# A change to a kernel

A Trainium2 kernel in Tile for eight cores. Each change is traced through the code before it is run; then its result is given, and at the end why.

## The inputs

From the reference program:

~~~python
kernel_name = 'mk_macaron_d1_jaxref_r2_50e679'
~~~

The reference program's inputs, by name, type and shape, before any split over the cores:

~~~text
L0_attn_x: bfloat16 [4, 4096, 512]
L0_attn_qkv_w: bfloat16 [1536, 512]
L0_attn_qkv_b: bfloat16 [1536]
L0_attn_rpb: bfloat16 [16, 25]
L0_attn_proj_w: bfloat16 [512, 512]
L0_attn_proj_b: bfloat16 [512]
L0_ffn_weight: bfloat16 [512, 512]
L0_ffn_bias: bfloat16 [512]
~~~

## The kernel

This version passes the check below.

~~~python
import concourse.bass as bass
from concourse import mybir
from concourse.libnrt import PhysicalAddress, get_dma_mask_from_physical, logical_to_physical_core_id
from concourse.masks import make_identity
A = mybir.AluOpType
F32 = mybir.dt.float32
BF = mybir.dt.bfloat16
I16 = mybir.dt.int16
ET = mybir.EngineType
ACT = mybir.ActivationFunctionType
AX = mybir.AxisListType.X
NTOK = 16384
OWN = 2048
HALO = 6
LOC = OWN + 2 * HALO
QH = 52
QP = 2 * QH
NB = 10
NBC = 6
KPAD = 2092
QPAD = NB * 2 * QP
SCALE = 32 ** -0.5
EPS = 1e-5
def input_shard_spec():
    return {}
def kernel(tc, ins, outs):
    nc = tc.nc
    xin = ins["L0_attn_x"].rearrange("b l d -> (b l) d")
    wqkv, bqkv = ins["L0_attn_qkv_w"], ins["L0_attn_qkv_b"]
    rpb, wp, bp = ins["L0_attn_rpb"], ins["L0_attn_proj_w"], ins["L0_attn_proj_b"]
    wf, bf = ins["L0_ffn_weight"], ins["L0_ffn_bias"]
    out = outs[0].rearrange("b l d -> (b l) d")
    pid = nc.partition_id()
    import contextlib
    with contextlib.ExitStack() as es:
        ec = es.enter_context
        const = ec(tc.sbuf_pool(name="const", bufs=1))
        big = ec(tc.sbuf_pool(name="big", bufs=1))
        wk = ec(tc.sbuf_pool(name="wk", bufs=2))
        wa = ec(tc.sbuf_pool(name="wa", bufs=3))
        sm = ec(tc.sbuf_pool(name="sm", bufs=6))
        cp = ec(tc.sbuf_pool(name="cp", bufs=2))
        xld = ec(tc.sbuf_pool(name="xld", bufs=4))
        pmm = ec(tc.psum_pool(name="pmm", bufs=2))
        ptr = ec(tc.psum_pool(name="ptr", bufs=2))
        psS = ec(tc.psum_pool(name="psS", bufs=2))
        pso = ec(tc.psum_pool(name="pso", bufs=2))
        def perm_view(ap):
            return ap.rearrange("p (b j) -> p j b", b=16)
        def jb(ap):
            return ap.rearrange("p (j b) -> p j b", b=16)
        ec(tc.manual_schedule(engines={ET.Pool}))
        gath = nc.dram_tensor("gath", [8, 8, 128, 1024], BF)
        wfn = cp.tile([128, 4, 512], BF, name="wn")
        for rt in range(4):
            nc.sync.dma_start(out=wfn[:, rt, :], in_=wf[:, :].rearrange("(b j) i -> j b i", j=32)[8 * rt:8 * rt + 8])
        xcur = {}
        def load_x(g):
            t = xld.tile([128, 2, 512], BF, name="xs")
            nc.sync.dma_start(out=t[:], in_=xin[bass.ds(pid * OWN + 256 * g, 256), :].rearrange("(p t) d -> p t d", t=2))
            xcur[g] = t
        load_x(0)
        xh = big.tile([12, 512], BF, name="xh")
        nc.sync.dma_start(out=xh[0:6, :], in_=xin[bass.ds((pid + 7) % 8 * OWN + (OWN - 6), 6), :])
        nc.sync.dma_start(out=xh[6:12, :], in_=xin[bass.ds((pid + 1) % 8 * OWN, 6), :])
        load_x(1)
        load_x(2)
        wqn = {}
        def load_wq(c):
            t = cp.tile([128, 4, 512], BF, name="wn")
            nc.scalar.dma_start(out=t[:], in_=wqkv[512 * c:512 * c + 512, :].rearrange("(t p) d -> p t d", p=128))
            wqn[c] = t
        load_wq(0)
        bq = const.tile([128, 12], BF, name="bq")
        nc.scalar.dma_start(out=bq[:], in_=bqkv[:].rearrange("(t p) -> p t", p=128))
        rp = const.tile([16, 25], BF, name="rp")
        nc.scalar.dma_start(out=rp[:], in_=rpb[:, :])
        brow = const.tile([128, 2, 512], BF, name="brow")
        nc.scalar.dma_start(out=brow[:, 0, :], in_=bf[:].unsqueeze(0).broadcast_to([128, 512]))
        nc.scalar.dma_start(out=brow[:, 1, :], in_=bp[:].unsqueeze(0).broadcast_to([128, 512]))
        ident = const.tile([128, 128], BF, name="ident")
        make_identity(nc, ident[:])
        mhalf = const.tile([128, 1], F32, name="mhalf")
        nc.vector.memset(mhalf[:], -0.5)
        bqf = const.tile([128, 12], F32, name="bqf")
        nc.vector.tensor_copy(bqf[:], bq[:])
        hb = const.tile([128, 512], BF, name="hb")
        xnT = big.tile([128, 4, KPAD], BF, name="xnT")
        QT = big.tile([128, 4, QPAD], BF, name="QT")
        KT = big.tile([128, 4, KPAD], BF, name="KT")
        aT = QT
        x1 = big.tile([128, 16, 512], BF, name="x1")
        x1h = big.tile([128, 512], BF, name="x1h")
        nc.gpsimd.memset(xnT[:, :, LOC:KPAD], 0.0)
        nc.gpsimd.memset(QT[:, :, OWN:QPAD], 0.0)
        nc.gpsimd.memset(KT[:, :, LOC:KPAD], 0.0)
        NV = 3
        vbuf = []
        for i in range(NV):
            vb = big.tile([128, 16, 33], BF, name=f"vb{i}")
            nc.gpsimd.memset(vb[:, :, 32:33], 1.0)
            vbuf.append(vb)
        NE = 6
        ebuf = []
        en = [0]
        for i in range(NE):
            eb = big.tile([128, 428], BF, name=f"eb{i}")
            nc.gpsimd.memset(eb[:, 416:428], 1.0)
            ebuf.append(eb)
        tmid = big.tile([128, 4, 4, QH], BF, name="tmid")
        tfull = big.tile([128, 4, 4, 6], BF, name="tfull")
        tfirst = big.tile([128, 4, 4, QH], BF, name="tfirst")
        tlast = big.tile([128, 4, 4, QH], BF, name="tlast")
        def tables():
            N = 128
            scr = [nc.dram_tensor(f"scr{k}", [16, 64, N], BF) for k in range(2)]
            er = const.tile([16, 2, N], BF, name="er")
            nc.vector.memset(er[:], 0.0)
            exr = const.tile([16, 25], BF, name="exr")
            nc.scalar.activation(exr[:], rp[:], ACT.Exp)
            rev = const.tile([16, 25], BF, name="rev")
            for idx in range(25):
                nc.vector.tensor_copy(rev[:, 24 - idx:25 - idx], exr[:, idx:idx + 1])
            nc.vector.tensor_copy(er[:, 0, 0:1], rev[:, 18:19])
            nc.vector.tensor_copy(er[:, 0, N - 12:N], rev[:, 6:18])
            nc.vector.tensor_copy(er[:, 1, 0:7], rev[:, 18:25])
            nc.vector.tensor_copy(er[:, 1, N - 18:N], rev[:, 0:18])
            for k in range(2):
                nc.scalar.dma_start(out=scr[k][:, :, :], in_=er[:, k, :].unsqueeze(1).broadcast_to([16, 64, N]))
            def toep(s, i0, n, j):
                flat = s[:, :, :].rearrange("h a n -> h (a n)")
                v = flat[:, 0:64 * (N - 1)].rearrange("h (p m) -> p h m", m=N - 1)
                return v[:, :, i0:i0 + n].rearrange("p (r j) m -> p r j m", j=4)[:, :, j, :]
            for j in range(4):
                for half in range(2):
                    nc.sync.dma_start(out=tmid[64 * half:64 * half + 64, j, :, :], in_=toep(scr[0], 0, QH, j))
                    nc.sync.dma_start(out=tfull[64 * half:64 * half + 64, j, :, :], in_=toep(scr[1], 14 * half, 6, j))
            pm = const.tile([128, 1], F32, name="pm")
            nc.gpsimd.memset(pm[:], 1.0)
            def keep(p0, lo, hi):
                nc.gpsimd.affine_select(out=pm[p0:p0 + 64, :], in_=pm[p0:p0 + 64, :], pattern=[[0, 1]], compare_op=A.is_ge,
                                        fill=0.0, base=-lo, channel_multiplier=1)
                nc.gpsimd.affine_select(out=pm[p0:p0 + 64, :], in_=pm[p0:p0 + 64, :], pattern=[[0, 1]], compare_op=A.is_ge,
                                        fill=0.0, base=hi, channel_multiplier=-1)
            keep(0, 6, 18)
            keep(64, 13, 25)
            return pm
        def tables2(pm):
            var = big.tile([128, 2, 16, 6], BF, name="var")
            nc.vector.tensor_scalar(var[:, 0, :, :], tfull[:].rearrange("p j r i -> p (j r) i"), pm[:, 0:1], None, A.mult)
            for half, i0 in ((0, 0), (1, 14)):
                nc.vector.tensor_copy(var[64 * half:64 * half + 64, 1, :, :],
                                      tmid[64 * half:64 * half + 64].rearrange("p j r i -> p (j r) i")[:, :, i0:i0 + 6])
            sel = big.tile([128, 16, 6], BF, name="sel")
            nc.sync.dma_start(out=sel[0:64, :, :], in_=var[0:64, bass.ds(pid % 2, 1), :, :].rearrange("p o c i -> p (o c) i"))
            nc.sync.dma_start(out=sel[64:128, :, :], in_=var[64:128, bass.ds((pid + 1) % 2, 1), :, :].rearrange("p o c i -> p (o c) i"))
            nc.vector.tensor_copy(tfirst[:], tmid[:])
            nc.vector.tensor_copy(tlast[:], tmid[:])
            nc.vector.tensor_copy(tfirst[0:64].rearrange("p j r i -> p (j r) i")[:, :, 0:6], sel[0:64, :, :])
            nc.vector.tensor_copy(tlast[64:128].rearrange("p j r i -> p (j r) i")[:, :, 14:20], sel[64:128, :, :])
        def quant(st, y, P, G, rstd=None, post=1.0, veng=None):
            veng = veng or nc.gpsimd
            ab = (wk if st else wa).tile([128, 2, 512], BF, name=f"ab{st}")
            yv = y[0:P, 0:G, :]
            amt = sm.tile([128, 2, 16], F32, name="am")
            am = amt[0:P, 0:G, :]
            nc.vector.tensor_reduce(am, yv.rearrange("p g (j b) -> p g b j", b=16), AX, A.max, apply_absolute_value=True)
            yield
            a = sm.tile([128, 2, 16], F32, name="a")
            av = a[0:P, 0:G, :]
            nc.vector.tensor_scalar(av, am, 1.0 / 7.5, 1e-30, A.mult, A.max)
            rf = sm.tile([128, 2, 16], F32, name="rf")
            nc.vector.reciprocal(rf[0:P, 0:G, :], av)
            d = sm.tile([128, 2, 16], BF, name="d")
            nc.vector.tensor_copy(d[0:P, 0:G, :], rf[0:P, 0:G, :])
            sb = sm.tile([128, 2, 16], BF, name="sb")
            sbv = sb[0:P, 0:G, :]
            yield
            v = wa.tile([128, 2, 512], BF, name=f"v{st}")
            for g in range(G):
                veng.tensor_tensor(jb(v[0:P, g, :]), jb(y[0:P, g, :]),
                                        d[0:P, g, :].unsqueeze(1).broadcast_to([P, 32, 16]), A.mult)
            yield
            if rstd is not None:
                s = sm.tile([128, 2, 16], F32, name="s")
                nc.gpsimd.tensor_tensor(s[0:P, 0:G, :], am, rstd[0:P, 0:G].unsqueeze(2).broadcast_to([P, G, 16]), A.mult)
                nc.gpsimd.tensor_scalar(sbv, s[0:P, 0:G, :], 1e-30, None, A.max)
            else:
                nc.gpsimd.tensor_scalar(sbv, av, post, None, A.mult)
            vv = v[0:P, 0:G, :]
            Mv = ab[0:P, 0:G, :]
            nc.vector.tensor_scalar(Mv.bitcast(I16), vv.bitcast(I16), 0x7f80, 0x40, A.bitwise_and, A.bitwise_or)
            nc.vector.tensor_scalar(Mv, Mv, 1.5, 16.0, A.max, A.mult)
            yield
            nc.vector.tensor_tensor(vv, vv, Mv, A.add)
            nc.vector.tensor_tensor(vv, vv, Mv, A.subtract)
            yield
            xd = v
            for g in range(G):
                nc.vector.tensor_tensor(jb(xd[0:P, g, :]), jb(v[0:P, g, :]),
                                        sb[0:P, g, :].unsqueeze(1).broadcast_to([P, 32, 16]), A.mult)
            yield
            return xd
        def run(*gens):
            live = [g for g in gens if g is not None]
            while live:
                for g in list(live):
                    try:
                        next(g)
                    except StopIteration:
                        live.remove(g)
        wfT = const.tile([128, 4, 512], BF, name="wfT")
        wqT = const.tile([128, 4, 1536], BF, name="wqT")
        wpT = const.tile([128, 4, 512], BF, name="wpT")
        def prep_wf(g):
            y = wk.tile([128, 2, 512], BF, name="y1")
            for u in range(2):
                nc.scalar.copy(jb(y[:, u, :]), perm_view(wfn[:, 2 * g + u, :]))
            yield
            wd = yield from quant(1, y, 128, 2, None, post=0.5, veng=nc.vector)
            for u in range(2):
                ps = ptr.tile([128, 4, 128], BF, name="tr")
                for k in range(4):
                    nc.tensor.transpose(ps[:, k, :], wd[:, u, 128 * k:128 * k + 128], ident[:])
                nc.scalar.copy(wfT[:, :, 128 * (2 * g + u):128 * (2 * g + u) + 128], ps[:])
                yield
        def prep_wq(c):
            if c:
                load_wq(c)
            for rt in range(4 * c, 4 * c + 4):
                src = wk.tile([128, 512], BF, name="wpm")
                nc.scalar.copy(jb(src[:]), perm_view(wqn[c][:, rt % 4, :]))
                ps = ptr.tile([128, 4, 128], BF, name="tr")
                for k in range(4):
                    nc.tensor.transpose(ps[:, k, :], src[:, 128 * k:128 * k + 128], ident[:])
                nc.scalar.copy(wqT[:, :, 128 * rt:128 * rt + 128], ps[:])
                yield
        bpe = const.tile([128, 512], BF, name="bpe")
        def prep_wp():
            wpn = cp.tile([128, 4, 512], BF, name="wn")
            for rt in range(4):
                nc.scalar.dma_start(out=wpn[:, rt, :], in_=wp[:, :].rearrange("(b j) i -> j b i", j=32)[8 * rt:8 * rt + 8])
            for rt in range(4):
                ps = ptr.tile([128, 4, 128], BF, name="tr")
                for k in range(4):
                    nc.tensor.transpose(ps[:, k, :], wpn[:, rt, 128 * k:128 * k + 128], ident[:])
                nc.scalar.copy(wpT[:, :, 128 * rt:128 * rt + 128], ps[:])
                yield
            bvb = wk.tile([128, 4, 128], BF, name="bvb")
            nc.gpsimd.tensor_copy(bvb[:], bq[:, 8:12].unsqueeze(2).broadcast_to([128, 4, 128]))
            ps = pmm.tile([128, 512], F32, name="mm")
            for k in range(4):
                nc.tensor.matmul(ps[:], lhsT=bvb[:, k, :], rhs=wpT[:, k, :], start=(k == 0), stop=(k == 3))
            nc.vector.tensor_tensor(jb(bpe[:]), jb(ps[:]), perm_view(brow[:, 1, :]), A.add)
            yield
        def rstd_from(vals, P, G, scale, eps):
            with tc.high_priority(offset=400):
                ve = sm.tile([128, 2], F32, name="ve")
                nc.gpsimd.tensor_scalar(ve[0:P, 0:G], vals, scale, eps, A.mult, A.add)
                rs = sm.tile([128, 2], F32, name="rs")
                nc.gpsimd.tensor_tensor(rs[0:P, 0:G], ve[0:P, 0:G], mhalf[0:P, 0:1].broadcast_to([P, G]), A.pow)
            return rs
        Q2 = 7.5 * 7.5
        def ffn_mm(st, xd, P, G):
            ps = ptr.tile([128, 4, 2, 128], BF, name="tr")
            for g in range(G):
                for k in range(4):
                    nc.tensor.transpose(ps[:, k, g, 0:P], xd[0:P, g, 128 * k:128 * k + 128], ident[0:P, 0:P])
            xT = wk.tile([128, 4, 2, 128], BF, name=f"xT{st}")
            with tc.high_priority(offset=300):
                nc.scalar.copy(xT[:, :, 0:G, 0:P], ps[:, :, 0:G, 0:P])
            yield
            for g in range(G):
                po = pmm.tile([128, 512], F32, name="mm")
                for k in range(4):
                    nc.tensor.matmul(po[0:P, :], lhsT=xT[:, k, g, 0:P], rhs=wfT[:, k, :], start=(k == 0), stop=(k == 3))
                yield g, po
        res = {}
        def A1(g, veng=None):
            halo = g < 0
            P, G = (12, 1) if halo else (128, 2)
            def src(u):
                return xh[:, :] if halo else xcur[g][:, u, :]
            mv = sm.tile([128, 2, 2], F32, name="mv")
            y = wa.tile([128, 2, 512], BF, name="y0")
            nm = sm.tile([128, 2], F32, name="nm")
            for u in range(G):
                st = sm.tile([128, 6], F32, name="st")
                nc.vector.bn_stats(st[0:P, :], src(u))
                nc.vector.bn_aggr(mv[0:P, u, :], st[0:P, :])
            nc.vector.tensor_scalar(nm[0:P, 0:G], mv[0:P, 0:G, 0], -1.0, None, A.mult)
            yield
            for u in range(G):
                nc.scalar.activation(jb(y[0:P, u, :]), perm_view(src(u)), ACT.Identity, bias=nm[0:P, u:u + 1])
            rs = rstd_from(mv[0:P, 0:G, 1], P, G, Q2, Q2 * EPS)
            yield
            xd = yield from quant(0, y, P, G, rs, veng=veng)
            res["A", g] = (xd, src)
        def A2(g):
            halo = g < 0
            P, G = (12, 1) if halo else (128, 2)
            xd, src = res.pop(("A", g))
            xb = wa.tile([128, 2, 512], BF, name="xb")
            for u in range(G):
                with tc.high_priority(offset=-300):
                    nc.gpsimd.tensor_tensor(jb(xb[0:P, u, :]), perm_view(src(u)), jb(hb[0:P, :]), A.add)
            sums = sm.tile([128, 2], F32, name="sums")
            ssq = sm.tile([128, 2], F32, name="ssq")
            nm2 = sm.tile([128, 2], F32, name="nm2")
            dsts = [x1h[0:P, :]] if halo else [x1[:, 2 * g + u, :] for u in range(G)]
            for it in ffn_mm(0, xd, P, G):
                if it is None:
                    yield
                    continue
                u, po = it
                with tc.high_priority(offset=300):
                    nc.vector.scalar_tensor_tensor(dsts[u], po[0:P, :], 1.0, xb[0:P, u, :], A.mult, A.add, accum_out=sums[0:P, u:u + 1])
                yield
            nc.vector.tensor_scalar(nm2[0:P, 0:G], sums[0:P, 0:G], -1.0 / 512, None, A.mult)
            for u in range(G):
                jk = wk.tile([128, 512], BF, name="jk")
                nc.scalar.activation(jk[0:P, :], dsts[u], ACT.Square, bias=nm2[0:P, u:u + 1], accum_out=ssq[0:P, u:u + 1])
            yield
            rs2 = rstd_from(ssq[0:P, 0:G], P, G, 1.0 / 512, EPS)
            yield
            xn = wk.tile([128, 2, 512], BF, name="xn")
            for u in range(G):
                with tc.high_priority(offset=300):
                    nc.vector.tensor_scalar(xn[0:P, u, :], dsts[u], nm2[0:P, u:u + 1], rs2[0:P, u:u + 1], A.add, A.mult)
            yield
            res["X", g] = (xn, dsts)
        def A3(g):
            halo = g < 0
            P, G = (12, 1) if halo else (128, 2)
            xn, dsts = res.pop(("X", g))
            ps = ptr.tile([128, 4, 2, 128], BF, name="tr")
            for u in range(G):
                for k in range(4):
                    nc.tensor.transpose(ps[:, k, u, 0:P], xn[0:P, u, 128 * k:128 * k + 128], ident[0:P, 0:P])
            if halo:
                nc.scalar.copy(xnT[:, :, 0:6], ps[:, :, 0, 0:6])
                nc.scalar.copy(xnT[:, :, OWN + 6:OWN + 12], ps[:, :, 0, 6:12])
            else:
                c = 6 + 256 * g
                with tc.high_priority(offset=300):
                    nc.scalar.copy(xnT[:, :, c:c + 256].rearrange("q k (p u) -> q k p u", u=2), ps[:].rearrange("q k u p -> q k p u"))
                for u in range(G):
                    with tc.high_priority(offset=-300):
                        nc.gpsimd.tensor_tensor(dsts[u], dsts[u], bpe[:], A.add)
            yield
        def B(g):
            c0, n = 6 + 256 * g, 256
            for r2 in range(2):
                ps = pmm.tile([128, 2, 256], F32, name="mm")
                for rr in range(2):
                    r = 2 * r2 + rr
                    for k in range(4):
                        nc.tensor.matmul(ps[:, rr, :], lhsT=wqT[:, k, 128 * r:128 * r + 128], rhs=xnT[:, k, c0:c0 + n],
                                         start=(k == 0), stop=(k == 3))
                for rr in range(2):
                    r = 2 * r2 + rr
                    with tc.high_priority(offset=300):
                        nc.scalar.activation(QT[:, r, c0 - 6:c0 - 6 + n], ps[:, rr, :], ACT.Identity, bias=bqf[:, r:r + 1])
                yield
                ps = pmm.tile([128, 2, 256], F32, name="mm")
                for rr in range(2):
                    r = 4 + 2 * r2 + rr
                    for k in range(4):
                        nc.tensor.matmul(ps[:, rr, :], lhsT=wqT[:, k, 128 * r:128 * r + 128], rhs=xnT[:, k, c0:c0 + n],
                                         start=(k == 0), stop=(k == 3))
                with tc.high_priority(offset=300):
                    nc.scalar.copy(KT[:, 2 * r2:2 * r2 + 2, c0:c0 + n], ps[:])
                yield
        def Bhalo():
            ps = pmm.tile([128, 4, 2, 6], F32, name="mm")
            for r in range(4):
                for e, c0 in enumerate((0, OWN + 6)):
                    for k in range(4):
                        nc.tensor.matmul(ps[:, r, e, :], lhsT=wqT[:, k, 512 + 128 * r:512 + 128 * r + 128],
                                         rhs=xnT[:, k, c0:c0 + 6], start=(k == 0), stop=(k == 3))
            for e, c0 in enumerate((0, OWN + 6)):
                nc.scalar.copy(KT[:, :, c0:c0 + 6], ps[:, :, e, :])
            yield
        def C(b):
            Es = []
            vbs = []
            for pr in range(2):
                q0 = QP * (2 * b + pr)
                vb = vbuf[(2 * b + pr) % NV]
                ps = pmm.tile([128, 512], F32, name="mm")
                for k in range(4):
                    for half in range(2):
                        s0 = q0 + QH * half
                        nc.tensor.matmul(ps[64 * half:64 * half + 64, :], lhsT=xnT[:, k, s0:s0 + 64],
                                         rhs=wqT[:, k, 1024:1536], start=(k == 0), stop=(k == 3))
                with tc.high_priority(offset=300):
                    nc.scalar.copy(vb[:, :, 0:32], ps[:].rearrange("p (h d) -> p h d", h=16))
                vbs.append(vb)
                yield
            for jp in range(2):
                sp = [psS.tile([128, 2, 4, QH], F32, name="S") for _ in range(2)]
                for pr in range(2):
                    for r in range(4):
                        for half in range(2):
                            s0 = QP * (2 * b + pr) + QH * half
                            for jj in range(2):
                                j = 2 * jp + jj
                                nc.tensor.matmul(sp[jj][64 * half:64 * half + 64, pr, r, :],
                                                 lhsT=KT[32 * j:32 * j + 32, r, s0:s0 + 64],
                                                 rhs=QT[32 * j:32 * j + 32, r, s0:s0 + QH], start=True, stop=True)
                yield
                for jj in range(2):
                    j = 2 * jp + jj
                    Ef = ebuf[en[0] % NE]
                    en[0] += 1
                    E = Ef[:, 0:416].rearrange("p (a r q) -> p a r q", a=2, r=4)
                    with tc.high_priority(offset=300):
                        nc.scalar.activation(E, sp[jj][:], ACT.Exp, scale=SCALE)
                    if b in (0, NB - 1):
                        for pr in range(2):
                            tab = tfirst if (b == 0 and pr == 0) else (tlast if (b == NB - 1 and pr == 1) else tmid)
                            nc.vector.tensor_tensor(E[:, pr], E[:, pr], tab[:, j], A.mult)
                    else:
                        with tc.high_priority(offset=300):
                            nc.vector.tensor_tensor(E, E, tmid[:, j].unsqueeze(1).broadcast_to([128, 2, 4, QH]), A.mult)
                    Es.append(Ef)
                    yield
            for pr in range(2):
                q0 = QP * (2 * b + pr)
                at = wk.tile([128, 16, 32], BF, name="at")
                for hf in range(2):
                    po = pso.tile([128, 8, 33], F32, name="po")
                    for hh in range(8):
                        h = 8 * hf + hh
                        j, r = h % 4, h // 4
                        for half in range(2):
                            e0 = QH * (4 * pr + r)
                            nc.tensor.matmul(po[64 * half:64 * half + 64, hh, :], lhsT=Es[j][64 * half:64 * half + 64, e0:e0 + 64],
                                             rhs=vbs[pr][64 * half:64 * half + 64, h, :], start=True, stop=True)
                    rc = sm.tile([128, 8], F32, name="rc")
                    with tc.high_priority(offset=300):
                        nc.vector.reciprocal(rc[:], po[:, :, 32])
                    with tc.high_priority(offset=300):
                        nc.vector.tensor_tensor(at[:, 8 * hf:8 * hf + 8, :], po[:, :, 0:32],
                                                rc[:].unsqueeze(2).broadcast_to([128, 8, 32]), A.mult)
                    yield
                ps2 = ptr.tile([128, 4, 128], BF, name="tr")
                for k in range(4):
                    nc.tensor.transpose(ps2[:, k, :], at[:, 4 * k:4 * k + 4, :].rearrange("p h d -> p (h d)"), ident[:])
                for half in range(2):
                    with tc.high_priority(offset=300):
                        nc.scalar.copy(aT[:, :, q0 + QH * half:q0 + QH * half + QH], ps2[:, :, 64 * half:64 * half + QH])
                yield
        def D1(t2, veng=None):
            G = 2
            sums = sm.tile([128, 2], F32, name="sums")
            ssq = sm.tile([128, 2], F32, name="ssq")
            nm2 = sm.tile([128, 2], F32, name="nm2")
            x2 = wa.tile([128, 2, 512], BF, name="x2")
            y = wk.tile([128, 2, 512], BF, name="y1")
            for g in range(G):
                t = 2 * t2 + g
                ps = pmm.tile([128, 512], F32, name="mm")
                for k in range(4):
                    nc.tensor.matmul(ps[:], lhsT=aT[:, k, 256 * t2 + g:256 * t2 + 256:2], rhs=wpT[:, k, :], start=(k == 0), stop=(k == 3))
                with tc.high_priority(offset=300):
                    nc.vector.scalar_tensor_tensor(x2[:, g, :], ps[:], 1.0, x1[:, t, :], A.mult, A.add, accum_out=sums[:, g:g + 1])
                yield
            nc.vector.tensor_scalar(nm2[:, 0:G], sums[:, 0:G], -1.0 / 512, None, A.mult)
            for g in range(G):
                nc.vector.tensor_scalar(y[:, g, :], x2[:, g, :], nm2[:, g:g + 1], None, A.add)
                jk = wk.tile([128, 512], BF, name="jk")
                nc.scalar.activation(jk[:], x2[:, g, :], ACT.Square, bias=nm2[:, g:g + 1], accum_out=ssq[:, g:g + 1])
            yield
            rs = rstd_from(ssq[:, 0:G], 128, G, Q2 / 512, Q2 * EPS)
            xd = yield from quant(1, y, 128, G, rs, veng=veng)
            for g in range(G):
                with tc.high_priority(offset=-300):
                    nc.gpsimd.tensor_tensor(x2[:, g, :], x2[:, g, :], hb[:], A.add)
            res["D", t2] = (xd, x2)
        def D2(t2):
            xd, x2 = res.pop(("D", t2))
            mine = cp.tile([128, 2, 512], BF, name="mine")
            for it in ffn_mm(1, xd, 128, 2):
                if it is None:
                    yield
                    continue
                g, po = it
                with tc.high_priority(offset=300):
                    nc.vector.tensor_tensor(mine[:, g, :].rearrange("p (b j) -> p j b", b=16), jb(po[:]), jb(x2[:, g, :]), A.add)
                yield
            to_rank0(t2, mine)
            yield
        last = {}
        def to_rank0(c, mine):
            if c < NBC:
                inc = cc.remote_dma_broadcast_einops(gath[c], mine[:].rearrange("p t d -> p (t d)"), remote_sem=cc.sems[c],
                                                     repeat="R p f -> S R p f")
                cc.wait_inc(cc.sems[c], inc, acquire=[gath[:, :, :, :]])
                rows = out[:, :].rearrange("(r c p t) d -> r c p (t d)", r=8, c=8, t=2)
                nc.sync.dma_start(out=rows[:, c], in_=gath[c])
                return
            last[c] = mine
            if c < 7:
                return
            for arm in tc.SwitchCoreId([ET.Pool, ET.SP]):
                rank, base = arm.logical % 8, arm.logical - arm.logical % 8
                pas = [PhysicalAddress.from_phys(logical_to_physical_core_id(base + r, arm.node_id_4), node_id=arm.node_id_4)
                       for r in range(8)]
                masks = [get_dma_mask_from_physical(p.phys, pas[0].phys) for p in pas]
                for c, mine in last.items():
                    if rank:
                        cc.remote_dma(gath[c, rank], mine[:].rearrange("p t d -> p (t d)"), remote_sem=cc.sems[c],
                                      pid=pas[0].pnc, routing_id=pas[0].rid, dma_engine_mask=masks[rank])
                    else:
                        rows = out[:, :].rearrange("(r c p t) d -> r c p (t d)", r=8, c=8, t=2)
                        nc.sync.dma_start(out=rows[0, c], in_=mine[:].rearrange("p t d -> p (t d)"))
                        cc.wait_inc(cc.sems[c], sum(m.bit_count() for m in masks[1:]), acquire=[gath[:, :, :, :]])
                        nc.sync.dma_start(out=rows[1:8, c], in_=gath[c, 1:8])
        def chain(*gens):
            for g in gens:
                yield from g
        run(prep_wf(0), prep_wf(1), A1(0, nc.vector), prep_wq(0))
        nc.gpsimd.tensor_scalar(jb(hb[:]), perm_view(brow[:, 0, :]), 0.5, None, A.mult)
        run(A1(1, nc.vector), prep_wq(1), prep_wq(2))
        pm = tables()
        run(A2(0), A1(-1), prep_wp())
        run(A1(2), chain(A2(-1), A3(-1)))
        bwin = {0: [0], 1: [1], 2: [2], 3: [3], 4: [4, 5], 5: [6], 6: [7], 7: [8, 9]}
        cc = ec(tc.collective(replica_groups=[list(range(8))], shared_outs=[gath[:, :, :, :]], sems=8))
        for s in range(2, 13):
            if s + 1 < 8:
                load_x(s + 1)
            gens = []
            if s < 10:
                gens.append(chain(A3(s - 2), B(s - 2)))
            if s == 12:
                gens += [D2(6), D2(7)]
            elif s >= 6:
                gens.append(D2(s - 6))
            if s == 11:
                gens += [D1(6, nc.vector), D1(7)]
            elif 5 <= s < 11:
                gens.append(D1(s - 5))
            if 3 <= s < 11:
                gens.append(chain(*[C(b) for b in bwin[s - 3]]))
            if s == 3:
                tables2(pm)
                run(Bhalo())
            if s < 9:
                gens.append(A2(s - 1))
            if s < 7:
                gens.append(A1(s + 1))
            run(*gens)
~~~

## The check

Each version is built for the chip and then run in the instruction-level simulator with its race detector on. The run must end, and the outputs must be finite and agree with the reference within bounds. A version can fail by a data race, a semaphore race, a deadlock, NaN or inf, wrong values, a read of memory that it has not written, or a refusal by the build. The simulator fills memory that was never written with NaN and refuses most reads of bytes that still belong to an earlier tile. Tile gives a tile its slot at its first write; tiles of one tag take their slots in the order in which the code first writes them, while other ready work may be reordered; a deadlock over slots is found when the kernel is built.

## Change 1, to the kernel above

~~~diff
--- before.py
+++ after.py
@@ -16,7 +16,6 @@
 QH = 52
 QP = 2 * QH
 NB = 10
-NBC = 6
 KPAD = 2092
 QPAD = NB * 2 * QP
 SCALE = 32 ** -0.5
@@ -40,7 +39,7 @@
         wa = ec(tc.sbuf_pool(name="wa", bufs=3))
         sm = ec(tc.sbuf_pool(name="sm", bufs=6))
         cp = ec(tc.sbuf_pool(name="cp", bufs=2))
-        xld = ec(tc.sbuf_pool(name="xld", bufs=4))
+        xld = ec(tc.sbuf_pool(name="xld", bufs=5))
         pmm = ec(tc.psum_pool(name="pmm", bufs=2))
         ptr = ec(tc.psum_pool(name="ptr", bufs=2))
         psS = ec(tc.psum_pool(name="psS", bufs=2))
@@ -160,7 +159,6 @@
             nc.vector.tensor_copy(tlast[64:128].rearrange("p j r i -> p (j r) i")[:, :, 14:20], sel[64:128, :, :])
         def quant(st, y, P, G, rstd=None, post=1.0, veng=None):
             veng = veng or nc.gpsimd
-            ab = (wk if st else wa).tile([128, 2, 512], BF, name=f"ab{st}")
             yv = y[0:P, 0:G, :]
             amt = sm.tile([128, 2, 16], F32, name="am")
             am = amt[0:P, 0:G, :]
@@ -187,7 +185,10 @@
                 nc.gpsimd.tensor_scalar(sbv, s[0:P, 0:G, :], 1e-30, None, A.max)
             else:
                 nc.gpsimd.tensor_scalar(sbv, av, post, None, A.mult)
+            return v, sb
+        def quant2(v, sb, P, G):
             vv = v[0:P, 0:G, :]
+            ab = wk.tile([128, 2, 512], BF, name="M")
             Mv = ab[0:P, 0:G, :]
             nc.vector.tensor_scalar(Mv.bitcast(I16), vv.bitcast(I16), 0x7f80, 0x40, A.bitwise_and, A.bitwise_or)
             nc.vector.tensor_scalar(Mv, Mv, 1.5, 16.0, A.max, A.mult)
@@ -217,7 +218,8 @@
             for u in range(2):
                 nc.scalar.copy(jb(y[:, u, :]), perm_view(wfn[:, 2 * g + u, :]))
             yield
-            wd = yield from quant(1, y, 128, 2, None, post=0.5, veng=nc.vector)
+            v, sb = yield from quant(1, y, 128, 2, None, post=0.5, veng=nc.vector)
+            wd = yield from quant2(v, sb, 128, 2)
             for u in range(2):
                 ps = ptr.tile([128, 4, 128], BF, name="tr")
                 for k in range(4):
@@ -282,7 +284,7 @@
             def src(u):
                 return xh[:, :] if halo else xcur[g][:, u, :]
             mv = sm.tile([128, 2, 2], F32, name="mv")
-            y = wa.tile([128, 2, 512], BF, name="y0")
+            y = wk.tile([128, 2, 512], BF, name="y0")
             nm = sm.tile([128, 2], F32, name="nm")
             for u in range(G):
                 st = sm.tile([128, 6], F32, name="st")
@@ -294,13 +296,18 @@
                 nc.scalar.activation(jb(y[0:P, u, :]), perm_view(src(u)), ACT.Identity, bias=nm[0:P, u:u + 1])
             rs = rstd_from(mv[0:P, 0:G, 1], P, G, Q2, Q2 * EPS)
             yield
-            xd = yield from quant(0, y, P, G, rs, veng=veng)
+            v, sb = yield from quant(0, y, P, G, rs, veng=veng)
+            res["A1", g] = (v, sb, src)
+        def A1b(g):
+            P, G = (12, 1) if g < 0 else (128, 2)
+            v, sb, src = res.pop(("A1", g))
+            xd = yield from quant2(v, sb, P, G)
             res["A", g] = (xd, src)
         def A2(g):
             halo = g < 0
             P, G = (12, 1) if halo else (128, 2)
             xd, src = res.pop(("A", g))
-            xb = wa.tile([128, 2, 512], BF, name="xb")
+            xb = wk.tile([128, 2, 512], BF, name="xb")
             for u in range(G):
                 with tc.high_priority(offset=-300):
                     nc.gpsimd.tensor_tensor(jb(xb[0:P, u, :]), perm_view(src(u)), jb(hb[0:P, :]), A.add)
@@ -473,10 +480,14 @@
                 nc.scalar.activation(jk[:], x2[:, g, :], ACT.Square, bias=nm2[:, g:g + 1], accum_out=ssq[:, g:g + 1])
             yield
             rs = rstd_from(ssq[:, 0:G], 128, G, Q2 / 512, Q2 * EPS)
-            xd = yield from quant(1, y, 128, G, rs, veng=veng)
+            v, sb = yield from quant(1, y, 128, G, rs, veng=veng)
             for g in range(G):
                 with tc.high_priority(offset=-300):
                     nc.gpsimd.tensor_tensor(x2[:, g, :], x2[:, g, :], hb[:], A.add)
+            res["D1", t2] = (v, sb, x2)
+        def D1b(t2):
+            v, sb, x2 = res.pop(("D1", t2))
+            xd = yield from quant2(v, sb, 128, 2)
             res["D", t2] = (xd, x2)
         def D2(t2):
             xd, x2 = res.pop(("D", t2))
@@ -489,66 +500,61 @@
                 with tc.high_priority(offset=300):
                     nc.vector.tensor_tensor(mine[:, g, :].rearrange("p (b j) -> p j b", b=16), jb(po[:]), jb(x2[:, g, :]), A.add)
                 yield
-            to_rank0(t2, mine)
-            yield
-        last = {}
-        def to_rank0(c, mine):
-            if c < NBC:
-                inc = cc.remote_dma_broadcast_einops(gath[c], mine[:].rearrange("p t d -> p (t d)"), remote_sem=cc.sems[c],
-                                                     repeat="R p f -> S R p f")
-                cc.wait_inc(cc.sems[c], inc, acquire=[gath[:, :, :, :]])
-                rows = out[:, :].rearrange("(r c p t) d -> r c p (t d)", r=8, c=8, t=2)
-                nc.sync.dma_start(out=rows[:, c], in_=gath[c])
-                return
-            last[c] = mine
-            if c < 7:
-                return
+            pending[t2] = mine
+            yield
+        pending = {}
+        def send():
+            rows = out[:, :].rearrange("(r c p t) d -> r c p (t d)", r=8, c=8, t=2)
             for arm in tc.SwitchCoreId([ET.Pool, ET.SP]):
                 rank, base = arm.logical % 8, arm.logical - arm.logical % 8
                 pas = [PhysicalAddress.from_phys(logical_to_physical_core_id(base + r, arm.node_id_4), node_id=arm.node_id_4)
                        for r in range(8)]
                 masks = [get_dma_mask_from_physical(p.phys, pas[0].phys) for p in pas]
-                for c, mine in last.items():
+                for c, mine in pending.items():
                     if rank:
                         cc.remote_dma(gath[c, rank], mine[:].rearrange("p t d -> p (t d)"), remote_sem=cc.sems[c],
                                       pid=pas[0].pnc, routing_id=pas[0].rid, dma_engine_mask=masks[rank])
                     else:
-                        rows = out[:, :].rearrange("(r c p t) d -> r c p (t d)", r=8, c=8, t=2)
+                        if c == 0:
+                            cc.wait_entry_barrier(synchronizes=[gath[:, :, :, :]])
                         nc.sync.dma_start(out=rows[0, c], in_=mine[:].rearrange("p t d -> p (t d)"))
                         cc.wait_inc(cc.sems[c], sum(m.bit_count() for m in masks[1:]), acquire=[gath[:, :, :, :]])
                         nc.sync.dma_start(out=rows[1:8, c], in_=gath[c, 1:8])
+            pending.clear()
         def chain(*gens):
             for g in gens:
                 yield from g
-        run(prep_wf(0), prep_wf(1), A1(0, nc.vector), prep_wq(0))
+        run(prep_wf(0), prep_wf(1), chain(A1(0, nc.vector), A1b(0)), prep_wq(0))
         nc.gpsimd.tensor_scalar(jb(hb[:]), perm_view(brow[:, 0, :]), 0.5, None, A.mult)
-        run(A1(1, nc.vector), prep_wq(1), prep_wq(2))
+        run(chain(A1(1, nc.vector), A1b(1)), prep_wq(1), prep_wq(2))
         pm = tables()
         run(A2(0), A1(-1), prep_wp())
-        run(A1(2), chain(A2(-1), A3(-1)))
-        bwin = {0: [0], 1: [1], 2: [2], 3: [3], 4: [4, 5], 5: [6], 6: [7], 7: [8, 9]}
+        run(A1(2), chain(A1b(-1), A2(-1), A3(-1)))
         cc = ec(tc.collective(replica_groups=[list(range(8))], shared_outs=[gath[:, :, :, :]], sems=8))
-        for s in range(2, 13):
-            if s + 1 < 8:
-                load_x(s + 1)
-            gens = []
-            if s < 10:
-                gens.append(chain(A3(s - 2), B(s - 2)))
-            if s == 12:
-                gens += [D2(6), D2(7)]
-            elif s >= 6:
-                gens.append(D2(s - 6))
-            if s == 11:
-                gens += [D1(6, nc.vector), D1(7)]
-            elif 5 <= s < 11:
-                gens.append(D1(s - 5))
-            if 3 <= s < 11:
-                gens.append(chain(*[C(b) for b in bwin[s - 3]]))
-            if s == 3:
+        bat = {2: [0], 3: [1], 4: [2], 5: [3], 6: [4, 5], 7: [6], 8: [7], 9: [8, 9]}
+        for s in range(1, 13):
+            if s + 2 < 8:
+                load_x(s + 2)
+            if s == 2:
                 tables2(pm)
                 run(Bhalo())
-            if s < 9:
-                gens.append(A2(s - 1))
-            if s < 7:
-                gens.append(A1(s + 1))
+            gens = []
+            if 1 <= s <= 8:
+                gens.append(chain(A3(s - 1), B(s - 1)))
+            gens += [D2(t) for t in {6: [0], 7: [1], 8: [2], 9: [3], 10: [4], 11: [5, 6], 12: [7]}.get(s, [])]
+            if s in bat:
+                gens.append(chain(*[C(b) for b in bat[s]]))
+            if s <= 7:
+                gens.append(A2(s))
+            gens += [D1b(t) for t in {5: [0], 6: [1], 7: [2], 8: [3], 9: [4], 10: [5], 11: [7]}.get(s, [])]
+            if s + 1 <= 7:
+                gens.append(A1b(s + 1))
+            if 4 <= s <= 9:
+                gens.append(D1(s - 4))
+            if s == 10:
+                gens += [chain(D1(6, nc.vector), D1b(6)), D1(7)]
+            if s + 2 <= 7:
+                gens.append(A1(s + 2))
             run(*gens)
+            if pending:
+                send()
~~~

### Trace

1. The hunks, in order.
- `NBC` is removed and `xld` goes from 4 to 5 slots of tag `xs`.
- `quant` loses `ab0`/`ab1` and now ends with `return v, sb`. A new `quant2` allocates tag `M` in `wk` (2 slots).
- `prep_wf` calls both halves.
- `y0` and `xb` move from `wa` (3) to `wk` (2).
- `A1` is split into `A1` and `A1b`, and `D1` into `D1` and `D1b`, through `res`. Tags `v0`, `v1`, `x2` (`wa`, 3 slots) and `sb` (`sm`, 6) now cross stage boundaries.
- `to_rank0` becomes `send`, with `pending`, `gath`, eight sems and `wait_entry_barrier`.
- The main loop runs s = 1..12 with new stage tables.

2. Space. Each [128,2,512] BF tile takes 2048 bytes per partition. `ab0` gives back 6 KiB, `ab1` 4, `y0` 2 and `xb` 2. `M` costs 4 and `xs` 2. The net change is minus 8 KiB, so space cannot be what refuses this version.

3. Names. Does each `res.pop` find its key?
- `A1(0)`, `A1b(0)` and `A1(1)`, `A1b(1)` are chained. `A1(-1)` runs in the third run and `A1b(-1)` in the fourth. `A1(2)` is in the fourth and `A1b(2)` at s=1.
- At a middle trip, s=5: `A2(5)` uses `A1b(5)` from s=4, `A1b(6)` uses `A1(6)` from s=4, `D1b(0)` uses `D1(0)` from s=4.
- At the end: `D2(5)` and `D2(6)` at s=11 use `D1b(5)` and the chained `D1b(6)` of s=10. `D2(7)` at s=12 uses `D1b(7)` of s=11.

All keys exist.

4. Attention windows. Does `C(b)` read KT or xnT before `B` writes it? `C(b)` reads key columns up to 208b+220 and query columns up to 208b+208. `B(g)` fills keys up to 262+256g.
- s=2, b=0: 220, with `B(0)` at s=1 giving 262.
- s=6, b=5: 1260, with `B(4)` at s=5 giving 1286.
- s=8, b=7: 1676, with `B(6)` giving 1798.
- s=9, b=9: 2092, with `B(7)` at s=8 giving 2054; the rest is `Bhalo` (2054 to 2060, run at s=2) and the memset tail.

For `D1(t)`, columns to 256t+256 are needed: `D1(3)` at s=7 needs 1024 and `C(5)` at s=6 reached 1248; `D1(5)` at s=9 needs 1536 and `C(7)` reached 1664. Every value is written in an earlier stage.

5. Tag `v0`, 3 slots. At step s the live tiles are v(s), read by `A2`'s transposes, v(s+1) and v(s+2). v(s-1) was released a step earlier. The startup order is 0, 1, -1, 2; tile 2 needs tile 0 gone, and `A2(0)` is in the previous run. This fits.

6. Tag `M`, 2 slots. The first run has three users. The two `prep_wf` write `M` in round 5 and finish the subtract in round 6. `A1b(0)` writes its own in round 6 after both of them in the list, so the slots come free from earlier code. Later steps have two users at most at once. `sb` peaks at four of six. `y0` and `xb` are one per step, `xs` holds about three of five.

7. Tag `v1`, 3 slots, at s=10. v1(4) is released by `D2(4)`'s transposes in round 1, leaving v1(5), v1(6), v1(7). Three fit.

8. Tag `x2`, 3 slots. x2(t) is first written by the `scalar_tensor_tensor` of `D1(t)` and last read by `D2(t)`'s `tensor_tensor(mine[:, g, :]..., jb(x2[:, g, :]))`. On a middle trip, s=8: `D2(2)`, `D1b(3)`, `D1(4)` hold x2(2), x2(3), x2(4), exactly three. At s=10, `D2(4)`, `D1b(5)`, `D1(6)` and `D1(7)` involve x2(4), x2(5), x2(6), x2(7). x2(5) stays until `D2(5)` at s=11. That is four tiles in three slots, so x2(7) can only take x2(4)'s slot. Can x2(4) be released before it is needed?

9. The rounds of s=10, with gens `D2(4)`, `D1b(5)`, `chain(D1(6), D1b(6))`, `D1(7)`, and tag `mm` of `pmm` with two slots:
- Round 1: `D2(4)` only transposes, copies xT1 and yields. `D1(6)` g=0 writes mm a, and `D1(7)` g=0 writes mm b.
- Round 2: `D2(4)` g=0 writes mm c, `D1(6)` g=1 writes mm d, `D1(7)` g=1 writes mm e.
- Round 3: `D2(4)` g=1 writes mm f, then reads x2(4) for the last time.

10. Could reordering rescue this, since only Pool is under `manual_schedule` and the vector queue may be reordered? Follow the slots. a is drained into x2(6), which has the slot that x2(3) left at s=9. b waits for x2(7), which has no slot. c takes a's slot and is drained by `mine` g=0. d takes it next and drains into x2(6). e takes it next, and its reader writes x2(7) g=1, also without a slot. Now b and e hold both `mm` slots. f comes after e in code order within one tag, so it cannot be written first. x2(4) is released only after f is read. So x2(7) waits on x2(4), x2(4) on f, f on b or e, and b and e on x2(7). The vector queue's freedom does not help, because the missing operand is a PSUM tile. This is a closed cycle on every schedule.

11. Remaining places. `mine` in `cp` has two slots: at s=11 tiles 5 and 6 are both pending and `send` follows, so they fit. In `send`, nonzero ranks write `gath[c, rank]` with `cc.sems[c]`, one semaphore per chunk, and rank 0 waits for the sum of masks 1..7 before reading `gath[c, 1:8]`. `wait_entry_barrier` stands at c == 0 on rank 0. How the builder treats that call is not printed, and the Trainium skill does not say.

12. Weighing. Data dependences, names and space close. The one fault is at s=10, where a fourth `x2` tile is needed while the two `mm` slots are held by `D1(7)`. It is certain, and is met as the kernel is built, before any simulated race or value could show. The forecast is a deadlock over slots.

Verdict before the run: it deadlocks (chance of passing: 5 in 100).

### Result

The version deadlocked.

~~~text
concourse.bass_interp.DeadlockException: Deadlock detected!
Tile x2_6644 (needed by I-6651, InstTensorScalarPtr from kernel.py::474) is waiting for a slot of tag 'x2' (without tag= or offset=, a tile's tag is its name) of pool 'wa' (bufs=3); all of that tag's slots are held by x2_4587, x2_5538, x2_6633.
Tile mm_6672 (needed by I-6673, InstMatmult from kernel.py::278) is waiting for a slot of tag 'mm' (without tag= or offset=, a tile's tag is its name) of pool 'pmm' (bufs=2); all of that tag's slots are held by mm_6646, mm_6666.
If the tiles on a line above must be live at the same time, raise bufs= for their tag or give some of them another tag.
Core 0, ins I-6674, InstMatmult from kernel.py::278 deadlocked waiting for instruction I-6673, InstMatmult from kernel.py::278 to start in instruction I-6674
Core 0, ins I-6675, InstMatmult from kernel.py::278 deadlocked waiting for instruction I-6674, InstMatmult from kernel.py::278 to start in instruction I-6675
Core 0, ins I-6677, InstTensorTensor from kernel.py::501 deadlocked waiting for instruction I-6676, InstMatmult from kernel.py::278 to complete in instruction I-6677
Core 0, ins I-6687, InstTensorScalarPtr from kernel.py::476 deadlocked waiting for instruction I-6651, InstTensorScalarPtr from kernel.py::474 to complete in instruction I-6687
Core 0, ins I-6687, InstTensorScalarPtr from kernel.py::476 deadlocked waiting for instruction I-6671, InstTensorScalarPtr from kernel.py::474 to complete in instruction I-6687
Core 0, ins I-6688, InstTensorScalarPtr from kernel.py::478 deadlocked waiting for instruction I-6651, InstTensorScalarPtr from kernel.py::474 to complete in instruction I-6688
Core 0, ins I-6688, InstTensorScalarPtr from kernel.py::478 deadlocked waiting for instruction I-6687, InstTensorScalarPtr from kernel.py::476 to complete in instruction I-6688
[cut]
~~~

## Trying a fix

Steps 8 to 10 found it. `x2_6644`, needed by I-6651, is x2(7); `x2_4587`, `x2_5538` and `x2_6633` are x2(4), x2(5) and x2(6). `mm_6646` and `mm_6666` are b and e; `mm_6672`, needed by I-6673, is f. A fourth `x2` slot breaks the cycle.

~~~diff
--- before.py
+++ after.py
@@ -464,5 +464,5 @@
             ssq = sm.tile([128, 2], F32, name="ssq")
             nm2 = sm.tile([128, 2], F32, name="nm2")
-            x2 = wa.tile([128, 2, 512], BF, name="x2")
+            x2 = xld.tile([128, 2, 512], BF, name="x2")
             y = wk.tile([128, 2, 512], BF, name="y1")
             for g in range(G):
~~~

In `xld` tag `x2` has five slots of its own against four live tiles, so b and e drain without waiting for x2(4), and f gets a slot. Space rises by 10 minus 6 KiB, still 4 KiB below the passing kernel. At s=10 tag `v1` needs exactly three slots, with v1(4) released by transposes that need no `mm` tile. The remaining risk is `send`, above all `wait_entry_barrier` in only one arm, which the build had not yet proved. A pass is likelier than not. Chance of passing: 77 in 100.

The patched version passed the check.

The run confirms that a separate five-slot `x2` tag cures the deadlock, and that the check accepts `send` with `wait_entry_barrier` in rank 0's arm; the patched version was not run on a chip. No ordering is added and the split stages stay. The patch gives up 4 KiB per partition; the fifth slot is one more than the four live tiles. Tag `v1`, exactly full at s=10, held without a change.

## Why change 1 failed

The rule that decides the case is in the stated check: tiles of one tag are first written in code order, so an `mm` tile needed for a release cannot pass the earlier ones that wait for it. Before the change `D1` fed `D2` one step later. The trip with both last producers, s=11, held `x2` tiles 5, 6 and 7, exactly the three slots of `wa`.

On a chip. The build stops while the instructions are being ordered, so no program exists and nothing reaches a chip.

The trace in hindsight. The deciding steps 8 to 10 hold. Step 11 leaves `wait_entry_barrier` open; the pass of the patched version settles that doubt only for the check. The trace named no second fault, and none showed.

To carry over. When a change splits a software-pipeline stage so that a tile lives one step longer, recount that tag's live tiles at the trip where two producers run together. Then check whether the release that must come first needs a slot of another tag that the waiting producers already hold.
